# A change to a kernel

A Trainium2 kernel in raw Bass. Each change is traced through the code before it is run; then its result is given, and at the end why.

## The inputs

From the reference program:

~~~python
kernel_name = 'mk_xattn_ffn_d4_seqx_r8_908b7e'
~~~

The reference program's inputs, by name, type and shape:

~~~text
x: float32 [4, 256, 128]
ctx_1024: float32 [4, 256, 128]
itok_BxS_0_7: int32 [4, 256]
itok_BxS_0_4092: int32 [4, 256]
mask_1x1xSxS2_bk1: bool [1, 1, 256, 256]
mask_BxS2_bf1: bool [4, 256]
L0_xattn_w_q: float32 [128, 1024]
L0_xattn_w_k: float32 [128, 1024]
L0_xattn_w_v: float32 [128, 1024]
L0_xattn_w_o: float32 [1024, 128]
L0_ffn_wqkv: float32 [2, 128, 1536]
L0_ffn_q_scale: float32 [2, 64]
L0_ffn_k_scale: float32 [2, 64]
L0_ffn_wo: float32 [2, 512, 128]
L0_ffn_ln_g: float32 [2, 128]
L0_ffn_ln_b: float32 [2, 128]
L0_ffn_w1: float32 [2, 128, 682]
L0_ffn_b1: float32 [2, 682]
L0_ffn_w2: float32 [2, 341, 128]
L0_ffn_b2: float32 [2, 128]
L1_xattn_g_x: float32 [128]
L1_xattn_b_x: float32 [128]
L1_xattn_g_l: float32 [128]
L1_xattn_b_l: float32 [128]
L1_xattn_Wq: float32 [128, 1024]
L1_xattn_Wkv: float32 [128, 2048]
L1_xattn_Wout: float32 [1024, 128]
L1_xattn_g_o: float32 [128]
L1_xattn_b_o: float32 [128]
L1_ffn_router_w: float32 [8, 128]
L1_ffn_w_fc: float32 [8, 512, 128]
L1_ffn_w_proj: float32 [8, 128, 512]
L1_ffn_shared_fc: float32 [512, 128]
L1_ffn_shared_proj: float32 [128, 512]
L2_xattn_Wqj: float32 [128, 128]
L2_xattn_Wkj: float32 [128, 128]
L2_xattn_Wvj: float32 [128, 128]
L2_xattn_Wqi: float32 [128, 128]
L2_xattn_Wki: float32 [128, 128]
L2_xattn_Wvi: float32 [128, 128]
L2_xattn_Wout: float32 [128, 128]
L2_xattn_gain: float32 []
L2_xattn_council_weights: float32 [2]
L2_ffn_router_w: float32 [4, 128]
L2_ffn_rn_g: float32 [128]
L2_ffn_rn_b: float32 [128]
L2_ffn_w1: float32 [4, 128, 256]
L2_ffn_ln_g: float32 [4, 256]
L2_ffn_ln_b: float32 [4, 256]
L2_ffn_w2: float32 [4, 256, 128]
L2_ffn_on_g: float32 [128]
L2_ffn_on_b: float32 [128]
L3_ffn_attn_nw: float32 [128]
L3_ffn_attn_nb: float32 [128]
L3_ffn_wg: float32 [128, 8]
L3_ffn_inter_w: float32 [8, 128, 512]
L3_ffn_inter_b: float32 [8, 512]
L3_ffn_output_w: float32 [8, 512, 128]
L3_ffn_output_b: float32 [8, 128]
L3_ffn_res_inter_w: float32 [128, 512]
L3_ffn_res_inter_b: float32 [512]
L3_ffn_res_output_w: float32 [512, 128]
L3_ffn_res_output_b: float32 [128]
L3_ffn_res_coef: float32 [128, 2]
~~~

## The kernel

This version passes the check below. Parts that the changes do not touch are left out, as marked.

~~~python
import numpy as np
import concourse.bass as bass
from concourse import mybir
from contextlib import ExitStack
F32 = mybir.dt.float32
BF16 = mybir.dt.bfloat16
I32 = mybir.dt.int32
U32 = mybir.dt.uint32
U8 = mybir.dt.uint8
ALU = mybir.AluOpType
ACT = mybir.ActivationFunctionType
AX = mybir.AxisListType
B, S, D = 4, 256, 128
P = 128
NT = S // P
# ... lines 16 to 18 left out
DH = 64
H16, H8 = 16, 8
BANK = 512
# ... lines 22 to 26 left out
MASKED = -1.0e30
LN_EXP = "natural_log_exp_and_others"
def linker(engine, sem):
    count = [0]
    def link(ins):
        count[0] += 1
        ins.then_inc(sem, 1)
        engine.wait_ge(sem, count[0])
    return link
class Net:
# ... lines 37 to 43 left out
    def signals(self, n):
        return self.pool[:n]
    def end_phase(self):
        self.nc.all_engine_barrier(sems_to_clear=range(self.pool[0].num, self.pool[-1].num + 1))
def dve_stats(nc, link, net, rows, n, eps, var_ready):
    for t in range(n):
        last = nc.vector.bn_stats(net.stats[:, t, :], rows(t))
    link(last)
    for t in range(n):
        last = nc.vector.bn_aggr(net.mv[:, t, :], net.stats[:, t, :])
    link(last)
    nc.vector.tensor_scalar(net.veps[:, 0:n], net.mv[:, 0:n, 1], eps, None, ALU.add).then_inc(var_ready, 1)
def act_rsqrt_seed(nc, act, link, net, n, var_ready, k, seed_ready):
    act.wait_ge(var_ready, k)
    link(nc.scalar.activation(net.lnv[:, 0:n], net.veps[:, 0:n], ACT.Ln))
    nc.scalar.activation(net.seed[:, 0:n], net.lnv[:, 0:n], ACT.Exp, scale=-0.5).then_inc(seed_ready, 1)
def dve_rsqrt(nc, dve, link, net, n, seed_ready, k, out, factor=1.0):
    dve.wait_ge(seed_ready, k)
    y, v, t = net.seed[:, 0:n], net.veps[:, 0:n], net.nwt[:, 0:n]
    link(nc.vector.scalar_tensor_tensor(t, y, -0.5 * factor, y, ALU.mult, ALU.mult))
    link(nc.vector.tensor_tensor(t, t, v, ALU.mult))
    link(nc.vector.scalar_tensor_tensor(out, t, 1.5 * factor, y, ALU.add, ALU.mult))
def dve_normalise(nc, net, out, rows, n):
    for t in range(n):
        last = nc.vector.tensor_scalar(out(t), rows(t), net.mv[:, t, 0:1], net.rstd[:, t:t + 1],
                                       ALU.subtract, ALU.mult)
    return last
def pe_projections(nc, pe, net, tiles, banks, tile_ready, emptied, first=0):
    for j, products in enumerate(tiles):
        if j >= banks:
            pe.wait_ge(emptied[j % 2], (j - banks) // 2 + 1)
        for a, b, stationary, moving in products:
            last = nc.tensor.matmul(net.ps[:, (j + first) % banks, a:b], stationary, moving, start=True, stop=True)
        last.then_inc(tile_ready, 1)
def empty_projections(nc, engine, copy, net, outs, banks, which, tile_ready, emptied, first=0):
    for j, out in enumerate(outs):
        if j % 2 == which:
            engine.wait_ge(tile_ready, j + 1)
            copy(out, net.ps[:, (j + first) % banks, :]).then_inc(emptied[which], 1)
def evac_counts(n):
    return ((n + 1) // 2, n // 2)
class PairAttention:
    CHUNK = 256
    def __init__(self, net, pairs, mask, qT, kT, v, scale, out, sems, banks=(0, 2, 4, 6), act_copies_out=True):
        self.act_copies_out = act_copies_out
        self.net, self.pairs, self.mask, self.qT, self.kT, self.v, self.scale, self.out = net, pairs, mask, qT, kT, v, scale, out
# ... lines 90 to 92 left out
        segments = pairs[0][1]
        self.ns = len(segments)
        self.cols = [sum(end for _, _, end in segments[:i]) for i in range(self.ns)]
        self.blocks, self.products, at = [], [], 0
# ... lines 97 to 103 left out
        self.steps = len(pairs) + 3
# ... lines 105 to 108 left out
    def keys(self, i):
        _, first, end = self.pairs[0][1][i]
# ... lines 111 to 113 left out
    def pe_scores(self, nc, pe, s):
        ns = self.ns
        where, segments = self.pairs[s]
# ... lines 117 to 119 left out
        for n, (i, a) in enumerate(chunks):
            qt, first, end = segments[i]
# ... lines 122 to 128 left out
        net = self.net
# ... lines 130 to 132 left out
        for src, dst in self.blocks:
# ... lines 134 to 136 left out
        net = self.net
# ... lines 138 to 142 left out
        for k, at, n, q in self.products:
# ... lines 144 to 147 left out
    def pe(self, nc, pe, between=lambda s, part: None, first=0, steps=None, before_scores=lambda s: None, before_values=lambda p: None):
# ... lines 149 to 170 left out
    def act(self, nc, act, between=lambda s, part: None, first=0, steps=None, before_out=lambda p: None):
        net, ns, n = self.net, self.ns, len(self.pairs)
        for s in range(first, steps or self.steps):
# ... lines 174 to 188 left out
            if 0 <= u < 2 * n:
# ... lines 190 to 192 left out
                nc.scalar.copy(net.probsT[:, u % 4, 0:self.width], net.ps[:, self.turn_bank + u % 2, 0:self.width]).then_inc(self.act_copied, 1)
            between(s, 2)
    def dve_invert(self, nc, dve, u):
        net, ns = self.net, self.ns
# ... lines 197 to 199 left out
        nc.vector.reciprocal(net.recip[:, u % 4, 0:ns], net.sums[:, u % 4, 0:ns]).then_inc(self.inverted, 1)
    def dve(self, nc, dve, between=lambda s, part: None, first=0, steps=None):
        net, n = self.net, len(self.pairs)
        for s in range(first, steps or self.steps):
            if 0 <= 2 * s - 1 < 2 * n:
                self.dve_invert(nc, dve, 2 * s - 1)
            if 0 <= s < n:
                where, segments = self.pairs[s]
# ... lines 208 to 229 left out
    def pool(self, nc, pool, between=lambda s, part: None, first=0, steps=None):
        net, n = self.net, len(self.pairs)
        for s in range(first, steps or self.steps):
            for part, u in ((0, 2 * s - 1), (2, 2 * s)):
                if 0 <= u < 2 * n:
                    pool.wait_ge(self.inverted, u + 1)
                    for i in range(self.ns):
                        x = net.probs[:, u % 4, self.keys(i)]
                        nc.gpsimd.tensor_scalar(x, x, net.recip[:, u % 4, i:i + 1], 1.0, ALU.mult, ALU.mult).then_inc(self.normed, 1)
                between(s, part)
def at_end(step_done):
    return lambda s, part: step_done(s) if part == 2 else None
def head_rows(h):
    return slice(DH * (h % 2), DH * (h % 2) + DH)
class OutProjection:
    def __init__(self, net, attn, qT, w, bank, result, of_pair, tile0=0):
        self.tile0 = tile0
        self.net, self.attn, self.qT, self.w, self.bank, self.result = net, attn, qT, w, bank, result
# ... lines 248 to 250 left out
    def products(self, nc, pe, a, b):
        for i, (p, c, t) in enumerate(self.jobs[a:b], a):
            if i == a or p != self.jobs[i - 1][0]:
                pe.wait_ge(self.attn.out_copied, p + 1)
# ... lines 255 to 257 left out
    def step_done(self, nc, pe, step):
        part = step - self.attn.out_start()
        if 0 <= part < 3:
            self.products(nc, pe, self.emitted, self.early * (part + 1) // 3)
            self.emitted = self.early * (part + 1) // 3
    def finish(self, nc, pe):
        self.products(nc, pe, self.emitted, len(self.jobs)).then_inc(self.result, 1)
def batch_rows(net):
    return net.x_all[:, bass.ds(net.batch * NT, NT), :]
def last_batch_rows(net, ap):
    return ap[:, bass.ds(net.batch * NT, NT), :]
def batch_columns(net, ap):
# ... lines 270 to 352 stand in the diff
    nc = net.nc
    (dve_link, act_link, cleared, zT_turned, zT_ready, qk_ready, rows_copied, squares_ready, cos_done, summed, sin_ready, front_var,
     front_seed, added, rotated, qk_turned, q_copied, k_copied, v_ready, v_copied, o_ready, z_ready, shifted, mlp_var,
     mlp_seed, rows_ready, hT_turned, hT_ready, gate_in, gated, hidden_ready, mlp_ready, z_done, *att) = net.signals(43)
    m = net.local
    half = slice(D // 2, D)
    HPS = H8 // 2
    S0, T0, PV, MLP, FRONT = 0, 2, 4, 5, 6
    FRONT_COLS, MLP_COLS = slice(0, 16 * NT), slice(16 * NT, 16 * NT + NT)
# ... lines 362 to 370 left out
    attn = PairAttention(net, [((i, hp), [(0, 0, P), (1, P // 2, S)]) for i in range(SLOTS) for hp in range(HPS)], net.band,
# ... lines 372 to 376 left out
    first, steps = -HPS - 1, HPS * SLOTS + 7
# ... lines 378 to 380 left out
    def seed(act, link, cols, var_ready, i, seed_ready):
        act.wait_ge(var_ready, i + 1)
        link(nc.scalar.activation(net.lnv[:, cols], net.veps[:, cols], ACT.Ln))
        nc.scalar.activation(net.seed[:, cols], net.lnv[:, cols], ACT.Exp, scale=-0.5).then_inc(seed_ready, 1)
    def newton(dve, link, cols, seed_ready, i, out, factor=1.0):
# ... lines 386 to 392 left out
    with nc.Block() as block:
        @block.tensor
        def _(pe):
            def turn_z(i):
                if i >= 1:
                    pe.wait_ge(q_copied, NT * i)
                if layer(i) == 1:
                    pe.wait_ge(z_done, i - B + 1)
# ... lines 401 to 403 left out
            def project_qk(i, t):
                if t == 0:
                    pe.wait_ge(zT_ready, 2 * (i + 1))
                    if i >= 1:
                        pe.wait_ge(k_copied, NT * i)
                    if i % B == 0:
                        pe.wait_ge(net.wf_loaded, net.wf_count * (layer(i) + 1))
# ... lines 411 to 417 left out
                last.then_inc(qk_ready, 1)
            def project_v(i):
                pe.wait_ge(cos_done, NT * (i + 1))
                if i >= 3:
                    pe.wait_ge(hidden_ready, len(HC) * (i - 2))
                for t in range(NT):
                    nc.tensor.matmul(net.ps[:, FRONT + t, :], m["hT"][:, i % 2, t * P:(t + 1) * P], weights(i)["qkv"][:, 2 * BANK:3 * BANK],
                                     start=True, stop=True).then_inc(v_ready, 1)
            def turn_qk(i, t):
                pe.wait_ge(rotated, NT * i + t + 1)
                if t == 0:
                    pe.wait_ge(v_copied, NT * (i + 1))
# ... lines 430 to 437 left out
            def project_out(i):
                pe.wait_ge(attn.out_copied, HPS * (i + 1))
# ... lines 440 to 445 left out
                last.then_inc(o_ready, 1)
# ... lines 447 to 476 left out
            def between(s, part):
                for step, at, piece in ((7, 0, project_out), (7, 2, shift_rows), (8, 2, turn_h), (9, 1, hidden), (10, 0, project_mlp),
                                        (-5, 2, turn_z), (-4, 0, lambda i: project_qk(i, 0)), (-4, 2, lambda i: project_qk(i, 1)),
                                        (-2, 1, project_v), (-2, 2, lambda i: turn_qk(i, 0)), (-1, 0, lambda i: turn_qk(i, 1))):
                    i = slot(s, part, step, at)
                    if i is not None:
                        piece(i)
# ... lines 484 to 492 left out
        def _(act):
# ... lines 494 to 497 left out
            def rows(i, t):
# ... lines 499 to 502 left out
                src = net.ps[:, FRONT:FRONT + 2, :].rearrange("p b n -> p (b n)")
# ... lines 504 to 509 left out
            def copy_v(i):
                for t in range(NT):
                    act.wait_ge(v_ready, NT * i + t + 1)
                    nc.scalar.copy(m["v"][:, i % 2, t, :], net.ps[:, FRONT + t, :]).then_inc(v_copied, 1)
# ... lines 514 to 524 left out
            def between(s, part):
# ... lines 526 to 537 left out
        def _(pool):
            def times_sin(i, t):
# ... lines 540 to 544 left out
                sin = net.sin_t[:, layer(i), t, :, :]
# ... lines 546 to 553 left out
            def between(s, part):
                for step, at, piece in ((-4, 0, lambda i: times_sin(i, 0)), (-4, 2, lambda i: add_sin(i, 0)), (-4, 2, lambda i: times_sin(i, 1)),
                                        (-3, 0, lambda i: add_sin(i, 1))):
                    i = slot(s, part, step, at)
                    if i is not None:
                        piece(i)
            attn.pool(nc, pool, between, first, steps)
        @block.vector
        def _(dve):
# ... lines 563 to 591 left out
                nc.vector.tensor_copy(m["kT"][:, i % 2, :, t * P:(t + 1) * P],
                                      net.ps[:, FRONT + 1, :].rearrange("p (m s) -> p m s", m=HPS)).then_inc(k_copied, 1)
            def add_output(i):
                dve.wait_ge(o_ready, i + 1)
                nc.vector.tensor_tensor(z(i), z(i), net.ps[:, MLP, 0:S].rearrange("p (t d) -> p t d", d=D), ALU.add).then_inc(z_ready, 1)
# ... lines 597 to 628 left out
            def between(s, part):
# ... lines 630 to 639 left out
def dve_norm_rows(nc, dve, link, net, src, out, n, eps, var_ready, seed_ready, k):
    dve_stats(nc, link, net, src, n, eps, var_ready)
    dve_rsqrt(nc, dve, link, net, n, seed_ready, k, net.rstd[:, 0:n])
    return dve_normalise(nc, net, out, src, n)
def spread(ap, n):
    return ap.unsqueeze(2).to_broadcast([P, ap.shape[1], n])
def dve_top2(nc, dve, link, net, logits, ne, probs, exp_in, exp_out, k, guard, comb, t0=0, n=T):
# ... lines 647 to 656 left out
        last = nc.vector.max(top[:, t, :], probs[:, t, :])
    link(last)
    for t in range(n):
        last = nc.vector.max_index(idx[:, t, :], top[:, t, :], probs[:, t, :])
# ... lines 661 to 670 left out
        last = nc.vector.tensor_tensor(eq[:, c], eq[:, c], spread(w2[:, :, c], ne), ALU.mult)
    link(last)
    link(nc.vector.tensor_tensor(comb, eq[:, 0], eq[:, 1], ALU.add))
def rows_of(ap):
    return lambda t: ap[:, t, :]
def layer1_attention(net):
# ... lines 677 to 679 left out
    NORM_IN, NORM_OUT = 4, 6
    emptied = (act_emptied, dve_emptied)
    w = net.w1
    tiles, outs = [], []
# ... lines 684 to 687 left out
        tiles.append([(0, BANK, w["kv"][:, m * P:(m + 1) * P], net.kv_in[:])])
        outs.append(net.kT[:, m, :])
    for t in range(4):
        for half in range(2):
            tiles.append([(0, BANK, net.kv_in[:, t * P:(t + 1) * P], w["kv"][:, 1024 + half * BANK:1024 + (half + 1) * BANK])])
            outs.append(net.v[:, t, half * BANK:(half + 1) * BANK])
    late_counts, counts = evac_counts(len(tiles) - 4), evac_counts(len(tiles))
    attn = PairAttention(net, [(hp, [(t, 0, 2 * S)]) for t in range(NT) for hp in range(H16 // 2)], net.kmask_all,
# ... lines 696 to 700 left out
    project = OutProjection(net, attn, net.qT, w["o"], 7, o_ready, lambda p: (p % 8, [p // 8]))
    with nc.Block() as block:
        @block.tensor
        def _(pe):
# ... lines 705 to 712 left out
            def step_done(step):
                if step == 0:
                    for which in range(2):
                        pe.wait_ge(emptied[which], counts[which])
                project.step_done(nc, pe, step)
# ... lines 718 to 720 left out
        def _(pool):
            attn.pool(nc, pool)
        @block.scalar
        def _(act):
# ... lines 725 to 729 left out
            def step_done(step):
                if step == NORM_IN:
                    act_rsqrt_seed(nc, act, link, net, NT, var_ready, 1, seed_ready)
            attn.act(nc, act, at_end(step_done))
        @block.vector
        def _(dve):
# ... lines 736 to 741 left out
            def step_done(step):
                if step == NORM_IN:
                    dve_stats(nc, link, net, last_o, NT, 1e-5, var_ready)
                if step == NORM_OUT:
                    dve_rsqrt(nc, dve, link, net, NT, seed_ready, 1, net.rstd[:, 0:NT])
                    link(dve_normalise(nc, net, last_o, last_o, NT))
                    nc.vector.tensor_tensor(last_rows, last_rows, net.row("L1_g_o", 0).unsqueeze(1).to_broadcast([P, NT, D]), ALU.mult)
# ... lines 749 to 759 left out
def pe_turn_rows(nc, net, src, banks, turned, halves=range(T * P // BANK)):
# ... lines 761 to 764 left out
def prepare_layer1(net):
    nc = net.nc
    dve_link, act_link, loaded, var_ready, seed_ready, rows_ready, turned = net.signals(7)
# ... lines 768 to 784 left out
        def _(pe):
            pe_turn_rows(nc, net, net.cn_all, (0, 1), turned)
            pe.wait_ge(rows_ready, 1)
            pe_turn_rows(nc, net, hn, (2, 3), turned)
# ... lines 789 to 801 left out
        def _(dve):
            link = linker(dve, dve_link)
            link(dve_norm_rows(nc, dve, link, net, rows_of(net.x_all), rows_of(zr), T, 1e-5, var_ready, seed_ready, 1))
            dve_norm_rows(nc, dve, link, net, rows_of(zr), rows_of(hn), T, 1e-5, var_ready, seed_ready, 2).then_inc(rows_ready, 1)
            dve.wait_ge(loaded, 32)
            nc.vector.tensor_scalar(net.kmask_f[:].rearrange("p b s -> p (b s)"), m["kmask"].bitcast(U8), -MASKED, MASKED, ALU.mult, ALU.add)
    net.end_phase()
def layer1_experts(net):
# ... lines 810 to 813 left out
    z, zT, relu, hid = m["z"], m["zT"], m["relu"], m["hid"]
# ... lines 815 to 857 left out
        def _(sp):
            sp.dma_start(m["ids_i"], net.d["ids"].rearrange("b s -> (b s)").unsqueeze(0)).then_inc(loaded, 16)
            sp.dma_start(net.ptr_i[:].rearrange("p (b t) -> p b t", b=B), net.d["ptr"].rearrange("b p t -> p b t")).then_inc(loaded, 16)
# ... lines 861 to 910 left out
        def _(pool):
            nc.gpsimd.tensor_tensor(net.x_all, net.x_all, net.row("L1_b_o", 0).unsqueeze(1).to_broadcast([P, T, D]),
                                    ALU.add).then_inc(biased, 1)
# ... lines 914 to 951 left out
def layer2_attention(net):
# ... lines 953 to 957 left out
    emptied = (act_emptied, dve_emptied)
    z, zT, q, k, v, hot, junk, mix, mixT, meanT = (m[n] for n in ("z", "zT", "q", "k", "v", "hot", "junk", "mix", "mixT", "meanT"))
    ctxT = net.ctxT_all[:].rearrange("p b s -> p (b s)")
# ... lines 961 to 963 left out
    tiles, outs = [], []
# ... lines 965 to 976 left out
    counts = evac_counts(len(tiles))
# ... lines 978 to 990 left out
        def _(sp):
            d, wi, wo = net.d, net.fc, net.proj
            sp.dma_start(wi[:, NE3, :], d["res_in"]).then_inc(net.w3_res, 16)
            sp.dma_start(wo[:, NE3, :, :], d["res_out"]).then_inc(net.w3_res, 16)
            sp.dma_start(wi[:, 0:NE3, :], d["inter"]).then_inc(net.w3_experts, 16)
            sp.dma_start(wo[:, 0:NE3, :, :], d["output"]).then_inc(net.w3_experts, 16)
# ... lines 997 to 1041 left out
        def _(pool):
            pool.wait_ge(ptr_ready, 1)
            for t in range(T):
                nc.gpsimd.tensor_scalar(hot[:, 2, t, :], net.iota[:, 0:S], r["ptr"][:, 2, t:t + 1], None, ALU.is_equal).then_inc(hot_ready, 1)
# ... lines 1046 to 1151 left out
def layer2_experts(net):
# ... lines 1153 to 1156 left out
    z, hn, zT, hnT, hid, hidT, sums = (m[n] for n in ("z", "hn", "zT", "hnT", "hid_rows", "hidT", "sums"))
    comb = net.comb[:, :, 0:NE2]
    halves = T * P // BANK
    cut = lambda t, e: hid[:, t, e * H2:(e + 1) * H2]
    mine = {e: [(t, k) for t in range(T) for k in range(NE2) if (k < 2 or k == 2 and t % 2 == 1) == (e == "dve")] for e in ("dve", "act")}
    jobs = [(j, c) for j in range(halves) for c in range(2 * NE2)]
    with nc.Block() as block:
# ... lines 1164 to 1244 left out
        def _(pool):
            pool.wait_ge(rows_ready, 1)
            nc.gpsimd.tensor_tensor(net.x_all, net.x_all, net.row("L2_on_b", 0).unsqueeze(1).to_broadcast([P, T, D]),
                                    ALU.add).then_inc(biased, 1)
        @block.vector
        def _(dve):
# ... lines 1251 to 1278 left out
            for n in range(halves * NE2):
                j, e = divmod(n, NE2)
                dve.wait_ge(out_ready, n + 1)
                for t in range(4 * j, 4 * j + 4):
                    src = net.ps[:, 3 + n % 3, (t % 4) * P:(t % 4 + 1) * P]
# ... lines 1284 to 1297 left out
def layer3_attention(net):
# ... lines 1299 to 1305 left out
    z, zT, probs, probsT = m["z"], m["zT"], m["probs3"], m["probsT3"]
# ... lines 1307 to 1310 left out
        def _(sp):
            d = net.d
            sp.dma_start(net.before, d["before"]).then_inc(net.w3_gate, 16)
            sp.dma_start(net.gate_w, d["gate"]).then_inc(net.w3_gate, 16)
            sp.dma_start(net.w2f["in"][:], d["iota"]).then_inc(net.w3_gate, 16)
# ... lines 1316 to 1378 left out
def layer3_experts(net, out):
# ... lines 1380 to 1385 left out
    at, start = {}, 0
    for name, n in dict(hot=T * NE3 * CAP, take=NE3 * T * P, a=T * D, aT=T * P, z=T * D, res=4 * T * P, sent=NE3 * CAP,
                        eo=NE3 * D, inter=2 * 4 * CAP, slots=T * P, diag=T * P).items():
        at[name] = net.arena[:, start:start + n]
# ... lines 1390 to 1398 left out
    iota, before, gate_w = net.w2f["in"], net.before, net.gate_w
# ... lines 1400 to 1408 left out
    with nc.Block() as block:
        @block.sync
        def _(sp):
            for t in range(T):
                sp.wait_ge(final, t + 1)
                sp.dma_start(out[t // NT, (t % NT) * P:(t % NT + 1) * P, :], net.x_all[:, t, :]).then_inc(written, 16)
            sp.wait_ge(written, 16 * T)
        @block.tensor
        def _(pe):
# ... lines 1418 to 1435 left out
            mask = r["mask"]
# ... lines 1437 to 1514 left out
        def _(pool):
            pool.wait_ge(spread_copied, HALF)
            for e in range(NE3):
                nc.gpsimd.tensor_scalar(take[:, e, :], at["slots"], net.col("L3_slot", e), None, ALU.is_equal).then_inc(take_ready, 1)
        @block.vector
        def _(dve):
# ... lines 1521 to 1551 left out
            nc.vector.tensor_tensor(r["mask"][:], net.iota[:, 0:NE3].unsqueeze(1).to_broadcast([P, T, NE3]), spread(idxf[:, :, 0], NE3),
                                    ALU.is_equal).then_inc(mask_ready, 1)
# ... lines 1554 to 1576 left out
            for e in range(NE3):
                dve.wait_ge(expert_ready, e + 1)
                nc.vector.tensor_tensor(eo[:, e, :], net.ps[:, 4 + e % 2, 0:D], net.row("L3_ob", e), ALU.add).then_inc(expert_copied, 1)
            for t in range(T):
                dve.wait_ge(mixed, t + 1)
                nc.vector.scalar_tensor_tensor(net.x_all[:, t, :], net.ps[:, t % 4, 0:D], r["p8"][:, t, 0:1], net.x_all[:, t, :],
                                               ALU.mult, ALU.add).then_inc(final, 1)
    net.end_phase()
def load_local_weights(net, sp, l):
    d, w = net.d, net.wf[l]
    sp.dma_start(w["qkv"][:], d["L0_ffn_wqkv"][l, :, :]).then_inc(net.wf_loaded, 16)
    sp.dma_start(w["o"][:], d["L0_ffn_wo"][l, :, :].rearrange("(c p) n -> p c n", p=P)).then_inc(net.wf_loaded, 16)
    sp.dma_start(w["w1"][:], d["L0_ffn_w1"][l, :, :]).then_inc(net.wf_loaded, 16)
    for c, (c0, cn) in enumerate(HC):
        sp.dma_start(w["w2"][0:cn, c, :], d["L0_ffn_w2"][l, c0:c0 + cn, :]).then_inc(net.wf_loaded, 16)
def start(net):
    nc, d, m = net.nc, net.d, net.first
    dve_link, act_link, loaded, ctx_loaded, var_ready, seed_ready, rows_ready, turned = net.signals(8)
    halves = T * P // BANK
    with nc.Block() as block:
        @block.sync
        def _(sp):
            sp.dma_start(net.x_all, d["x"].rearrange("b (t p) d -> p (b t) d", p=P)).then_inc(loaded, 16)
            sp.dma_start(net.ident[:], d["ident"]).then_inc(loaded, 16)
            sp.dma_start(m["mask0_w"].rearrange("p (t k) -> p t k", t=NT), d["mask0"].rearrange("(t p) k -> p t k", p=P)).then_inc(loaded, 16)
            sp.dma_start(net.ctxT_all[:], d["ctxT"].rearrange("b d s -> d b s")).then_inc(ctx_loaded, 16)
            sp.dma_start(net.cn_all[:], d["ctx"].rearrange("b (t p) d -> p (b t) d", p=P)).then_inc(ctx_loaded, 16)
            for name in "qkv":
                sp.dma_start(net.w0[name][:], d["L0_xattn_w_" + name]).then_inc(net.w0_loaded, 16)
            sp.dma_start(net.w0["o"][:], d["L0_xattn_w_o"].rearrange("(c p) n -> p c n", p=P)).then_inc(net.w0_loaded, 16)
            for dst, name in ((m["band"], "band"), (m["causal"], "causal")):
                sp.dma_start(dst.rearrange("p (t k) -> p t k", t=NT), d[name].rearrange("(t p) k -> p t k", p=P)).then_inc(net.tables_loaded, 16)
            for dst, name in ((net.next_row, "next_row"), (net.next_tile, "next_tile")):
                sp.dma_start(dst[:], d[name]).then_inc(net.tables_loaded, 16)
            sp.dma_start(net.iota[:], d["iota"][:, 0:S]).then_inc(net.tables_loaded, 16)
            sp.dma_start(net.cols[:], d["cols"]).then_inc(net.tables_loaded, 16)
            sp.dma_start(net.rows[:], d["rows"]).then_inc(net.tables_loaded, 16)
            for table, name in ((net.cos_t, "cos"), (net.sin_t, "sin")):
                sp.dma_start(table[:, 0, :, :, :], d[name]).then_inc(net.tables_loaded, 16)
            load_local_weights(net, sp, 0)
        @block.tensor
        def _(pe):
            pe.wait_ge(rows_ready, 1)
            pe_turn_rows(nc, net, m["z"], (0, 1), turned)
        @block.scalar
        def _(act):
            nc.scalar.preload_act_table_set(LN_EXP)
            act_rsqrt_seed(nc, act, linker(act, act_link), net, T, var_ready, 1, seed_ready)
            for j in range(halves):
                act.wait_ge(turned, j + 1)
                nc.scalar.copy(net.zT_all[:, 2 * j:2 * j + 2, :].rearrange("p b s -> p (b s)"), net.ps[:, j, :])
        @block.vector
        def _(dve):
            link = linker(dve, dve_link)
            nc.vector.memset(net.x_padded[:, 0:NT, :], 0.0)
            nc.vector.memset(net.ones[:], 1.0)
            nc.vector.memset(net.ones_b[:], 1.0)
            nc.vector.memset(net.small["p4"][:], -1.0)
            nc.vector.memset(net.kmask[:], 0.0)
            dve.wait_ge(loaded, 48)
            dve_norm_rows(nc, dve, link, net, rows_of(net.x_all), rows_of(m["z"]), T, 1e-5, var_ready, seed_ready, 1).then_inc(rows_ready, 1)
# ... lines 1638 to 1683 stand in the diff
        assert start + size <= region.shape[1], (name, start + size, region.shape[1])
        at[name] = region[:, start:start + size]
        start += size
    return at
def program(nc, d, out):
    es = ExitStack()
    with es:
        net = Net(nc, es)
        net.d = d
        sb, sem = net.sb, net.sem
# ... lines 1694 to 1698 left out
        net.arena = arena
        at = carve(arena[:, 0:n_weights], weights)
        cut = lambda ap, c: ap.rearrange("p (c n) -> p c n", c=c)
        net.wf = [dict(qkv=at[f"wf_qkv{l}"], o=cut(at[f"wf_o{l}"], 4), w1=at[f"wf_1{l}"], w2=cut(at[f"wf_2{l}"], 3)) for l in range(2)]
        net.w1 = dict(q=at["w1q"], kv=at["w1kv"], o=cut(at["w1o"], 8))
        w0_region, work = arena[:, n_weights:n_weights + W0], arena[:, n_weights + W0:n_weights + W0 + WORK]
        w0 = carve(w0_region, dict(q=1024, k=1024, v=1024, o=1024))
        net.w0 = dict(q=w0["q"], k=w0["k"], v=w0["v"], o=cut(w0["o"], 8))
        att = carve(work, dict(probs=4 * BANK, probsT=4 * BANK, qT=8 * S, kT=16 * S, v=4096))
        net.qT, net.kT, net.v = cut(att["qT"], 8), cut(att["kT"], 8), cut(att["v"], 4)
        net.probs, net.probsT = cut(att["probs"], 4), cut(att["probsT"], 4)
        first = carve(att["v"][:, 2048:4096], dict(zT=T * P, band=NT * S, causal=NT * S))
        net.zT_all = cut(first["zT"], B)
        net.first = dict(z=cut(att["probs"][:, 0:T * D], T), band=first["band"], causal=first["causal"],
                         mask0_w=att["probsT"][:, 0:NT * S // 4].bitcast(I32))
        behind = carve(w0_region, dict(ctx=T * D, kv=B * 2 * S, kmask=B * S))
        net.ctx_all, net.kv_all, net.kmask_f = cut(behind["ctx"], T), cut(behind["kv"], B), cut(behind["kmask"], B)[0:1]
        norms = carve(att["kT"], dict(z=T * D, hn=T * D))
        net.prep1 = dict(kmask=att["qT"][0:1, 0:B * S // 4].bitcast(I32), **{n: cut(ap, T) for n, ap in norms.items()})
        both = sb("experts", [P, 2 * (NE1 + 1) * FF])
        experts = carve(both[:], dict(fc=(NE1 + 1) * FF, proj=(NE1 + 1) * 4 * D))
        net.fc, net.proj = cut(experts["fc"], NE1 + 1), experts["proj"].rearrange("p (e c d) -> p e c d", e=NE1 + 1, c=4)
# ... lines 1721 to 1726 stand in the diff
        by_slot = lambda ap, c: ap.rearrange("p (i c n) -> p i c n", i=2, c=c)
        net.local = dict(qT=by_slot(local["qT"], 4), kT=by_slot(local["kT"], 4), v=by_slot(local["v"], NT), qk=cut(local["qk"], NT),
                         out=cut(local["out"], 4), hn=cut(local["hn"], NT), hnT=local["hnT"], hT=cut(local["hT"], 2),
                         rot=cut(local["rot"], NT), gate=cut(local["gate"], 3), hid=cut(local["hid"], 3),
                         sin=cut(early["sin"], NT), squares=cut(early["squares"], NT))
        front, back = arena[:, 0:n_weights], arena[:, n_weights + T * D:n_weights + W0 + WORK]
        l1 = carve(back, dict(z=T * D, zT=T * P, relu=4 * BANK, hid=8 * BANK))
        l2_front = carve(front, dict(ids_i=B * S, ids_f=B * S, mix=8 * BANK, mixT=8 * BANK))
        l2_back = carve(back, dict(z=T * D, zT=T * P, q=2 * T * P, k=2 * T * P, v=T * 2 * D, hot=3 * T * S, junk=12 * S))
        f2 = carve(back, dict(z=T * D, zT=T * P, hn=T * D, hnT=T * P, sums=T * D, hidT=8 * T * P))
        l3 = carve(front, dict(probs=B * 3 * P, probsT=B * 3 * P))
        net.late = dict(z=cut(l1["z"], T), zT=l1["zT"], relu=cut(l1["relu"], 4), hid=l1["hid"].rearrange("p (a m s) -> p a m s", a=2, m=4),
                        ids_i=l2_front["ids_i"][0:1].bitcast(I32), ids_f=l2_front["ids_f"][0:1],
                        mix=l2_front["mix"].rearrange("p (a t l) -> p a t l", a=8, t=NT), mixT=cut(l2_front["mixT"], 8),
                        q=cut(l2_back["q"], 2), k=cut(l2_back["k"], 2), v=cut(l2_back["v"], T), junk=cut(l2_back["junk"], 12),
                        hot=l2_back["hot"].rearrange("p (w t l) -> p w t l", w=3, t=T), meanT=l2_back["z"],
                        hn=cut(f2["hn"], T), hnT=f2["hnT"], sums=cut(f2["sums"], T), hidT=cut(f2["hidT"], 8),
                        hid_rows=cut(front[:, 0:T * NE2 * H2], T), probs3=cut(l3["probs"], B), probsT3=cut(l3["probsT"], B))
        net.router1, net.router2 = sb("router1", [P, NE1]), sb("router2", [P, NE2])
        net.w2x = dict(q=sb("w2q", [P, 2, D]), k=sb("w2k", [P, 2, D]), v=sb("w2v", [P, 2 * D]), o=sb("w2o", [P, D]))
        net.w2f = dict([("in", sb("w2in", [P, NE2 * H2])), ("out", sb("w2out", [P, 2 * NE2, D]))])
        net.before, net.gate_w = net.w2f["out"][:, 0, :], net.w2f["out"][:, 1, 0:NE3 + 2]
        net.cols, net.rows = sb("cols", [P, d["cols"].shape[1]]), sb("rows", [P, d["rows"].shape[1]])
        net.col = lambda name, i: net.cols[:, COLS[name] + i:COLS[name] + i + 1]
        net.row = lambda name, i, n=D: net.rows[:, ROWS[name] + i * n:ROWS[name] + (i + 1) * n]
        net.band, net.causal, net.mask0 = (sb(n, [P, NT * S], BF16) for n in ("band", "causal", "mask0"))
        net.cos_t, net.sin_t = sb("cos_t", [P, 2, NT, 2, DH]), sb("sin_t", [P, 2, NT, 2, DH])
        net.ones, net.ones_b, net.iota = sb("ones", [P, P]), sb("ones_b", [P, P], BF16), sb("iota", [P, S])
        net.share, net.ident = sb("share", [P, 2]), sb("ident", [P, P])
        net.next_row, net.next_tile = sb("next_row", [P, P]), sb("next_tile", [P, P])
        net.x_padded, net.z_padded = sb("x_padded", [P, NT + T, D]), sb("z_padded", [P, NT + T, D])
        net.x_all, net.ctxT_all = net.x_padded[:, NT:NT + T, :], sb("ctxT_all", [P, B, S])
        net.ptr_i = sb("ptr_i", [P, T], I32)
        net.ctxT, net.zT = net.kv_in[:, 0:S], net.kv_in[:, S:2 * S]
        net.kmask, net.kmask_all = sb("kmask", [1, 2 * S], BF16), sb("kmask_all", [P, 2 * S], BF16)
# ... lines 1762 to 1767 left out
        net.small = dict(mx=sb("r_mx", [P, 16]), sm=sb("r_sm", [P, 16]), top=sb("r_top", [P, 8, 8]), idx=sb("r_idx", [P, 8, 8], U32),
                         idxf=sb("r_idxf", [P, 8, 8]), e=sb("r_e", [P, 8, 10]), p8=sb("r_p8", [P, 8, 8]), p4=sb("r_p4", [P, T, 8]),
                         w2=sb("r_w2", [P, T, 2])[:], eq=sb("r_eq", [P, 2, T, 8]), ptr=sb("r_ptr", [P, 4, T]), rel=sb("r_rel", [P, T]),
                         val=sb("r_val", [P, 6, T]), new=sb("r_new", [P, T]), any=sb("r_any", [P, T]), mask=sb("r_mask", [P, 8, 8]),
                         place=sb("r_place", [P, 8, 8]), **{"is": sb("r_is", [P, 5, T])})
        net.ps = es.enter_context(nc.psum_tensor("ps", [P, 8, BANK], F32))
        net.w0_loaded, net.w0_count = sem("w0_loaded"), 16 * 4
        net.tables_loaded, net.tables_count = sem("tables_loaded"), 16 * 9
        net.wf_loaded, net.wf_count = sem("wf_loaded"), 16 * 6
        net.w1_loaded, net.w1_count = sem("w1_loaded"), 16 * 3
        net.w1f_loaded, net.w1f_count = sem("w1f_loaded"), 16 * 3
# ... lines 1779 to 1788 stand in the diff
            net.batch = batch
            layer1_attention(net)
        layer1_experts(net)
        layer2_attention(net)
        layer2_experts(net)
        layer3_attention(net)
        layer3_experts(net, out)
def rotary_tables():
    half = np.arange(0, DH, 2, dtype=np.float32)
# ... lines 1798 to 1802 left out
    cos = np.concatenate([np.cos(angle), np.cos(angle)], -1)
    sin = np.concatenate([-np.sin(angle), np.sin(angle)], -1)
# ... lines 1805 to 1808 left out
ROWS = dict(q_scale=0, k_scale=128, L0_b2=256, L1_g_o=512, L1_b_o=640, L2_on_g=768, L2_on_b=896, council=1024, gain=1026,
# ... lines 1810 to 1825 left out
def packed_rows(a):
    row = np.zeros(ROWS["end"], np.float32)
# ... lines 1828 to 1832 left out
def laid_out(inputs):
    a = {k: np.asarray(v) for k, v in inputs.items()}
    c = np.ascontiguousarray
    cos, sin = rotary_tables()
# ... lines 1837 to 1871 left out
~~~

## The check

Each version is built for the chip and then run in the instruction-level simulator with its race detector on. The run must end, and the outputs must be finite and agree with the reference within bounds. A version can fail by a data race, a semaphore race, a deadlock, NaN or inf, wrong values, a read of memory that it has not written, or a refusal by the build. The simulator fills memory that was never written with NaN and refuses most reads of bytes that still belong to an earlier tile.

## Change 1, to the kernel above

~~~diff
--- before.py
+++ after.py
@@ -270,83 +270,143 @@
     return ap[:, bass.ds(net.batch, 1), :].rearrange("p b s -> p (b s)")
 def layer0_attention(net):
     nc = net.nc
-    (tile_ready, act_emptied, dve_emptied, ctxT_ready, zT_ready, o_ready, dve_link, act_link, var_ready, seed_ready,
-     *att) = net.signals(20)
-    NORM_IN, NORM_OUT, LAST_IN, LAST_OUT = 3, 4, 5, 6
-    emptied = (act_emptied, dve_emptied)
-    w = net.w0
-    tiles, outs = [], []
-    for m in range(0, 8, 2):
-        tiles.append([(i * S, (i + 1) * S, w["q"][:, (m + i) * P:(m + i + 1) * P], net.zT[:]) for i in range(2)])
-        outs.append(net.qT[:, m:m + 2, :])
-    for m in range(0, 8, 2):
-        tiles.append([(i * S, (i + 1) * S, w["k"][:, (m + i) * P:(m + i + 1) * P], net.ctxT[:]) for i in range(2)])
-        outs.append(net.kT[:, m:m + 2, 0:S])
-    n_qk = len(tiles)
-    for t in range(NT):
-        for half in range(2):
-            tiles.append([(0, BANK, net.ctxT[:, t * P:(t + 1) * P], w["v"][:, half * BANK:(half + 1) * BANK])])
-            outs.append(net.v[:, t, half * BANK:(half + 1) * BANK])
-    qk_counts, counts = evac_counts(n_qk), evac_counts(len(tiles))
-    attn = PairAttention(net, [(hp, [(0, 0, S), (1, 0, S)]) for hp in range(H16 // 2)], net.mask0,
-                         lambda hp, j, qt: net.qT[head_rows(j), hp, qt * P:(qt + 1) * P],
-                         lambda hp, j, a, b: net.kT[head_rows(j), hp, a:b],
-                         lambda hp, j, k: net.v[:, k, (2 * hp + j) * DH:(2 * hp + j + 1) * DH],
-                         lambda hp, j, qt: -DH ** -0.5, lambda hp, segments: net.qT[:, hp, :], att, act_copies_out=False)
-    project = OutProjection(net, attn, net.qT, w["o"], 7, o_ready, lambda p: (p, range(NT)))
+    (dve_link, act_link, qk_ready, qk_copied, v_ready, v_copied, o_ready, x_added, var_ready, seed_ready, shares_in, shares_out,
+     *att) = net.signals(22)
+    w, m = net.w0, net.cross0
+    HP, RING, OUT, QK, V = H16 // 2, 4, 5, 6, 7
+    N = B * HP
+    LAST = HP + 3
+    attn = PairAttention(net, [(p, [(0, 0, S), (1, 0, S)]) for p in range(N)], net.mask0,
+                         lambda p, j, qt: m["qk"][head_rows(j), p % RING, qt * P:(qt + 1) * P],
+                         lambda p, j, a, b: m["qk"][head_rows(j), p % RING, S + a:S + b],
+                         lambda p, j, k: m["v"][:, p % RING, k, j * DH:(j + 1) * DH],
+                         lambda p, j, qt: -DH ** -0.5, lambda p, segments: m["out"][:, p % RING, :], att, banks=(0, 1, 2, 4))
+    first, steps = -3, N + 6
+    norms = [(k, b) for s in range(steps) for b in range(B) for k, at in (("ctx", HP * b), ("x", HP * b + LAST)) if at == s]
+    turn_of = {norm: n + 1 for n, norm in enumerate(norms)}
+    def rows_in(k, b):
+        return rows_of((net.cn_all if k == "ctx" else net.x_all)[:, b * NT:(b + 1) * NT, :])
+    def rows_out(k, b):
+        return rows_in(k, b) if k == "ctx" else rows_of(net.z_padded[:, NT + b * NT:NT + (b + 1) * NT, :])
+    def starting(s):
+        return [(k, b) for k, b in norms if s == HP * b + (0 if k == "ctx" else LAST)]
     with nc.Block() as block:
-        @block.vector
-        def _(dve):
-            nc.vector.tensor_copy(net.ctxT[:], batch_columns(net, net.ctxT_all)).then_inc(ctxT_ready, 1)
-            empty_projections(nc, dve, nc.vector.tensor_copy, net, outs, 8, 1, tile_ready, emptied, 2)
-            link = linker(dve, dve_link)
-            tile = lambda ap: lambda t: ap[:, bass.ds(net.batch * NT + t, 1), :].rearrange("p t d -> p (t d)")
-            last_x, last_z = tile(net.x_padded), tile(net.z_padded)
-            ctx = [net.cn_all[:, bass.ds(net.batch * NT + t, 1), :].rearrange("p t d -> p (t d)") for t in range(NT)]
-            def step_done(step):
-                if step == NORM_IN:
-                    dve_stats(nc, link, net, lambda t: ctx[t], NT, 1e-5, var_ready)
-                if step == NORM_OUT:
-                    dve_rsqrt(nc, dve, link, net, NT, seed_ready, 1, net.rstd[:, 0:NT])
-                    dve_normalise(nc, net, lambda t: ctx[t], lambda t: ctx[t], NT)
-                if step == LAST_IN:
-                    dve_stats(nc, link, net, last_x, NT, 1e-5, var_ready)
-                if step == LAST_OUT:
-                    dve_rsqrt(nc, dve, link, net, NT, seed_ready, 2, net.rstd[:, 0:NT])
-                    dve_normalise(nc, net, last_z, last_x, NT)
-            attn.dve(nc, dve, at_end(step_done))
-            dve.wait_ge(o_ready, 1)
-            x = batch_rows(net)
-            nc.vector.tensor_tensor(x, x, net.ps[:, 7, 0:S].rearrange("p (t d) -> p t d", d=D), ALU.add)
+        @block.sync
+        def _(sp):
+            d = net.d
+            sp.wait_ge(net.wf_loaded, net.wf_count)
+            load_local_weights(net, sp, 1)
+            sp.dma_start(net.w1["q"], d["L1_xattn_Wq"]).then_inc(net.w1_loaded, 16)
+            sp.dma_start(net.w1["kv"], d["L1_xattn_Wkv"]).then_inc(net.w1_loaded, 16)
+            sp.dma_start(net.w1["o"], d["L1_xattn_Wout"].rearrange("(c p) n -> p c n", p=P)).then_inc(net.w1_loaded, 16)
+        @block.tensor
+        def _(pe):
+            pe.wait_ge(net.w0_loaded, net.w0_count)
+            def project_qk(p):
+                b, hp = divmod(p, HP)
+                if p >= 1:
+                    pe.wait_ge(qk_copied, p)
+                nc.tensor.matmul(net.ps[:, QK, 0:S], w["q"][:, hp * P:(hp + 1) * P], net.zT_all[:, b, :], start=True, stop=True)
+                nc.tensor.matmul(net.ps[:, QK, S:2 * S], w["k"][:, hp * P:(hp + 1) * P], net.ctxT_all[:, b, :],
+                                 start=True, stop=True).then_inc(qk_ready, 1)
+            def project_v(p):
+                b, hp = divmod(p, HP)
+                if p >= 1:
+                    pe.wait_ge(v_copied, p)
+                for t in range(NT):
+                    last = nc.tensor.matmul(net.ps[:, V, t * P:(t + 1) * P], net.ctxT_all[:, b, t * P:(t + 1) * P],
+                                            w["v"][:, hp * P:(hp + 1) * P], start=True, stop=True)
+                last.then_inc(v_ready, 1)
+            def project_out(p):
+                b, hp = divmod(p, HP)
+                pe.wait_ge(attn.out_copied, p + 1)
+                if hp == 0 and b >= 1:
+                    pe.wait_ge(x_added, b)
+                for t in range(NT):
+                    last = nc.tensor.matmul(net.ps[:, OUT, t * P:(t + 1) * P], m["out"][:, p % RING, t * P:(t + 1) * P], w["o"][:, hp, :],
+                                            start=hp == 0 and t == 0, stop=hp == HP - 1 and t == NT - 1)
+                if hp == HP - 1:
+                    last.then_inc(o_ready, 1)
+            def between(s, part):
+                if part == 0 and 0 <= s < N:
+                    project_v(s)
+                if part == 0 and 0 <= s - 4 < N:
+                    project_out(s - 4)
+                if part == 2 and 0 <= s + 3 < N:
+                    project_qk(s + 3)
+            attn.pe(nc, pe, between, first, steps, lambda s: pe.wait_ge(qk_copied, s + 1), lambda p: pe.wait_ge(v_copied, p + 1))
         @block.scalar
         def _(act):
-            nc.scalar.copy(net.zT[:], batch_columns(net, net.zT_all)).then_inc(zT_ready, 1)
-            empty_projections(nc, act, nc.scalar.copy, net, outs, 8, 0, tile_ready, emptied, 2)
             link = linker(act, act_link)
-            def step_done(step):
-                if step == NORM_IN:
-                    act_rsqrt_seed(nc, act, link, net, NT, var_ready, 1, seed_ready)
-                if step == LAST_IN:
-                    act_rsqrt_seed(nc, act, link, net, NT, var_ready, 2, seed_ready)
-            attn.act(nc, act, at_end(step_done))
-        @block.tensor
-        def _(pe):
-            pe.wait_ge(ctxT_ready, 1)
-            pe.wait_ge(zT_ready, 1)
-            pe.wait_ge(net.w0_loaded, net.w0_count)
-            pe_projections(nc, pe, net, tiles, 8, tile_ready, emptied, 2)
-            for which in range(2):
-                pe.wait_ge(emptied[which], qk_counts[which])
-            def step_done(step):
-                if step == 0:
-                    for which in range(2):
-                        pe.wait_ge(emptied[which], counts[which])
-                project.step_done(nc, pe, step)
-            attn.pe(nc, pe, at_end(step_done))
-            project.finish(nc, pe)
+            def copy_qk(p):
+                act.wait_ge(qk_ready, p + 1)
+                nc.scalar.copy(m["qk"][:, p % RING, :], net.ps[:, QK, :]).then_inc(qk_copied, 1)
+            def between(s, part):
+                if part == 0 and 0 <= s + 2 < N:
+                    copy_qk(s + 2)
+                if part == 2:
+                    for norm in starting(s - 1):
+                        act_rsqrt_seed(nc, act, link, net, NT, var_ready, turn_of[norm], seed_ready)
+                    if s == HP + 2:
+                        act.wait_ge(shares_in, 1)
+                        nc.scalar.activation(net.share[:], net.share[:], ACT.Exp).then_inc(shares_out, 1)
+            attn.act(nc, act, between, first, steps)
         @block.gpsimd
         def _(pool):
             attn.pool(nc, pool)
+        @block.vector
+        def _(dve):
+            link = linker(dve, dve_link)
+            def copy_v(p):
+                dve.wait_ge(v_ready, p + 1)
+                nc.vector.tensor_copy(m["v"][:, p % RING, :, :].rearrange("p t n -> p (t n)"), net.ps[:, V, 0:NT * P]).then_inc(v_copied, 1)
+            def add_output(b):
+                dve.wait_ge(o_ready, b + 1)
+                x = net.x_all[:, b * NT:(b + 1) * NT, :]
+                nc.vector.tensor_tensor(x, x, net.ps[:, OUT, 0:S].rearrange("p (t d) -> p t d", d=D), ALU.add).then_inc(x_added, 1)
+                dve.wait_ge(x_added, b + 1)
+            def tables(step):
+                first = net.first
+                share, scratch = net.share[:], net.rstd[:, 16:20]
+                if step == 0:
+                    dve.wait_ge(net.tables_loaded, net.tables_count)
+                    link(nc.vector.reduce_max(scratch[:, 0:1], net.row("council", 0, 2), AX.X))
+                    nc.vector.tensor_scalar(share, net.row("council", 0, 2), scratch[:, 0:1], None, ALU.subtract).then_inc(shares_in, 1)
+                elif step == 1:
+                    mask, src = net.causal, first["causal"]
+                    nc.vector.tensor_scalar(mask[:, 0:P], src[:, 0:P], MASKED, None, ALU.mult)
+                    nc.vector.tensor_scalar(mask[:, P:P + S], src[:, S:2 * S], MASKED, None, ALU.mult)
+                elif step == 2:
+                    mask, src = net.band, first["band"]
+                    nc.vector.tensor_scalar(mask[:, 0:P], src[:, 0:P], MASKED, None, ALU.mult)
+                    nc.vector.tensor_scalar(mask[:, P:P + S], src[:, S:2 * S], MASKED, None, ALU.mult)
+                elif step == 3:
+                    dve.wait_ge(shares_out, 1)
+                    link(nc.vector.reduce_sum(scratch[:, 1:2], share, AX.X))
+                    link(nc.vector.reciprocal(scratch[:, 2:3], scratch[:, 1:2]))
+                    nc.vector.tensor_scalar(share, share, scratch[:, 2:3], None, ALU.mult)
+                elif step < 8:
+                    l, a = ((1, 0), (1, 1), (0, 0), (0, 1))[step - 4]
+                    row = net.row(("q_scale", "k_scale")[a], l, DH).unsqueeze(1).to_broadcast([P, NT, DH])
+                    cos, sin, cos0, sin0 = (table[:, n, :, a, :] for n in (l, 0) for table in (net.cos_t, net.sin_t))
+                    nc.vector.tensor_tensor(cos, cos0, row, ALU.mult)
+                    nc.vector.tensor_tensor(sin[:, :, 0:32], sin0[:, :, 0:32], row[:, :, 32:64], ALU.mult)
+                    nc.vector.tensor_tensor(sin[:, :, 32:64], sin0[:, :, 32:64], row[:, :, 0:32], ALU.mult)
+            def between(s, part):
+                if part == 0:
+                    for k, b in starting(s - 2):
+                        dve_rsqrt(nc, dve, link, net, NT, seed_ready, turn_of[k, b], net.rstd[:, 0:NT])
+                        dve_normalise(nc, net, rows_out(k, b), rows_in(k, b), NT)
+                if part == 2:
+                    if 0 <= s < N:
+                        copy_v(s)
+                    if s >= LAST and (s - LAST) % HP == 0:
+                        add_output((s - LAST) // HP)
+                    for k, b in starting(s):
+                        dve_stats(nc, link, net, rows_in(k, b), NT, 1e-5, var_ready)
+                    if HP <= s < 2 * HP:
+                        tables(s - HP)
+            attn.dve(nc, dve, between, first, steps)
     net.end_phase()
 SLOTS = 2 * B
 def local_layers(net):
@@ -1638,46 +1698,6 @@
             nc.vector.tensor_scalar(net.mask0[:], m["mask0_w"].bitcast(U8), MASKED, None, ALU.mult)
             dve.wait_ge(ctx_loaded, 32)
     net.end_phase()
-def prepare_tables(net):
-    nc, d, m = net.nc, net.d, net.first
-    table_link, act_link, var_ready, seed_ready, shares_in, shares_out = net.signals(6)
-    with nc.Block() as block:
-        @block.sync
-        def _(sp):
-            sp.wait_ge(net.wf_loaded, net.wf_count)
-            load_local_weights(net, sp, 1)
-            sp.dma_start(net.w1["q"], d["L1_xattn_Wq"]).then_inc(net.w1_loaded, 16)
-            sp.dma_start(net.w1["kv"], d["L1_xattn_Wkv"]).then_inc(net.w1_loaded, 16)
-            sp.dma_start(net.w1["o"], d["L1_xattn_Wout"].rearrange("(c p) n -> p c n", p=P)).then_inc(net.w1_loaded, 16)
-        @block.scalar
-        def _(act):
-            act_rsqrt_seed(nc, act, linker(act, act_link), net, NT, var_ready, 1, seed_ready)
-            act.wait_ge(shares_in, 1)
-            nc.scalar.activation(net.share[:], net.share[:], ACT.Exp).then_inc(shares_out, 1)
-        @block.vector
-        def _(dve):
-            link = linker(dve, table_link)
-            last = slice((B - 1) * NT, B * NT)
-            dve_norm_rows(nc, dve, link, net, rows_of(net.x_all[:, last, :]), rows_of(net.z_padded[:, B * NT:(B + 1) * NT, :]), NT, 1e-5,
-                          var_ready, seed_ready, 1)
-            dve.wait_ge(net.tables_loaded, net.tables_count)
-            link(nc.vector.reduce_max(net.recip[:, 0, 0:1], net.row("council", 0, 2), AX.X))
-            nc.vector.tensor_scalar(net.share[:], net.row("council", 0, 2), net.recip[:, 0, 0:1], None, ALU.subtract).then_inc(shares_in, 1)
-            for mask, src in ((net.causal, m["causal"]), (net.band, m["band"])):
-                nc.vector.tensor_scalar(mask[:, 0:P], src[:, 0:P], MASKED, None, ALU.mult)
-                nc.vector.tensor_scalar(mask[:, P:P + S], src[:, S:2 * S], MASKED, None, ALU.mult)
-            for l in (1, 0):
-                for a, name in enumerate(("q_scale", "k_scale")):
-                    row = net.row(name, l, DH).unsqueeze(1).to_broadcast([P, NT, DH])
-                    cos, sin, cos0, sin0 = (table[:, n, :, a, :] for n in (l, 0) for table in (net.cos_t, net.sin_t))
-                    nc.vector.tensor_tensor(cos, cos0, row, ALU.mult)
-                    nc.vector.tensor_tensor(sin[:, :, 0:32], sin0[:, :, 0:32], row[:, :, 32:64], ALU.mult)
-                    nc.vector.tensor_tensor(sin[:, :, 32:64], sin0[:, :, 32:64], row[:, :, 0:32], ALU.mult)
-            dve.wait_ge(shares_out, 1)
-            link(nc.vector.reduce_sum(net.recip[:, 1, 0:1], net.share[:], AX.X))
-            link(nc.vector.reciprocal(net.recip[:, 2, 0:1], net.recip[:, 1, 0:1]))
-            nc.vector.tensor_scalar(net.share[:], net.share[:], net.recip[:, 2, 0:1], None, ALU.mult)
-    net.end_phase()
 def carve(region, sizes):
     at, start = {}, 0
     for name, size in sizes.items():
@@ -1721,6 +1741,8 @@
         early = carve(both[:], dict(sin=NT * 2 * BANK, squares=NT * 2 * BANK, spare=2 * NT * 2 * BANK, cn=T * D))
         net.cn_all = cut(early["cn"], T)
         net.kv_in = sb("kv_in", [P, 2 * S])
+        cross = carve(att["kT"], dict(qk=4 * 2 * S, v=4 * NT * P, out=4 * S))
+        net.cross0 = dict(qk=cut(cross["qk"], 4), v=cross["v"].rearrange("p (r t n) -> p r t n", r=4, t=NT), out=cut(cross["out"], 4))
         local = {**carve(w0_region, dict(kT=2 * 4 * S, v=2 * NT * BANK)), **carve(att["qT"], dict(qT=2 * 4 * S)),
                  **carve(att["kT"], dict(qk=NT * 2 * BANK, out=4 * S, hn=NT * D, hnT=S, hT=2 * S)),
                  **carve(att["v"], dict(rot=NT * 2 * BANK, gate=3 * S, hid=3 * S))}
@@ -1779,10 +1801,7 @@
         net.w2_loaded, net.w2_count = sem("w2_loaded"), 16 * 7
         net.w3_res, net.w3_gate, net.w3_experts = sem("w3_res"), sem("w3_gate"), sem("w3_experts")
         start(net)
-        with nc.Fori(0, B) as batch:
-            net.batch = batch
-            layer0_attention(net)
-        prepare_tables(net)
+        layer0_attention(net)
         local_layers(net)
         prepare_layer1(net)
         with nc.Fori(0, B) as batch:
~~~

### Trace

1. Hunks in order.
   - `layer0_attention` is rewritten from a per-batch body into one software pipeline over N = 32 pairs (4 batches × 8 head pairs). It uses `net.cross0` rings qk, v and out, 4 deep each. PSUM banks are OUT 5, QK 6, V 7, with attention `banks=(0, 1, 2, 4)`. It takes 22 semaphores, steps -3..37.
   - It absorbs the weight DMAs, the mask, rotary and council tables, and the row norms.
   - `prepare_tables` is deleted.
   - `net.cross0` is carved from `att["kT"]`.
   - The `Fori` over batches around layer 0 becomes one call.

2. Space and signals. `att["kT"]` holds 16*S = 4096 elements. The carve takes qk 4*2*256 = 2048, v 4*2*128 = 1024 and out 4*256 = 1024, which is exactly 4096, so `assert start + size <= region.shape[1]` holds. The named signals are 12 and 22-12 = 10 remain for `att`. The old body had 20-10 = 10, and the local phase has 43-33 = 10. The count agrees.

3. Do the rings overlap live bytes? `zT_all`, `band` and `causal` sit in the upper half of `att["v"]`; nothing in the new phase writes `net.v`. `m["z"]` sits in `att["probs"]`, last read by PE in `start`, before its `end_phase` barrier. `mask0_w` sits in `att["probsT"]` and is consumed in `start` by `nc.vector.tensor_scalar(net.mask0[:], ...)`. No overlap.

4. QK path, first trips. PE at s=-3, part 2, runs `project_qk(0)` with no wait. ACT at s=-2, part 0, runs `copy_qk(0)` on `qk_ready` 1. PE at s=-2, part 2, runs `project_qk(1)`, waiting `qk_copied` 1. Scores of pair 0 wait `qk_copied` 1. Middle, p=12: projected at PE step 9, copied at ACT step 10, scored at PE step 11. Last, p=31: projected at 28, copied at 29. Bank 6 is never rewritten before its copy, since `pe.wait_ge(qk_copied, p)` stands first.

5. Can `copy_qk(4)` overwrite slot 0 while scores 0 read it? It waits `qk_ready` 5, raised by `project_qk(4)` at PE step 1 part 2, after the scores of pair 0 at step -1. The Trainium skill's tensor engine page says matmuls start and complete in program order, so that count proves the scores are finished.

6. V path. `project_v(p)` runs at PE step p with `wait_ge(v_copied, p)`; DVE copies p at step p, part 2. Values of p wait `v_copied` p+1. For slot reuse, p=4 overwrites the data of pair 0. The default step count `len(pairs) + 3` puts the values of pair p no later than step p+2, so pair 0 is finished at PE step 2, before `project_v(4)` at step 4. The increment comes from the later matmul. The two V matmuls with `start=True` use disjoint columns and accumulate nothing, so the cleared bits do no harm.

7. Output path. `project_out(p)` runs at step p+4 and waits `attn.out_copied` p+1. Out slot p%4 is rewritten only after the values of p+4, at step p+5 or p+6, behind `project_out(p)` on PE. The values of p+4 come late enough only if they follow `project_out(p)` at step p+4, and they do.

8. Accumulation in bank 5. `start=hp == 0 and t == 0` clears the bank once. The t=1 matmul of hp 0 finds clear bits and overwrites; later matmuls add. This is the idiom the Trainium skill's PSUM page allows for disjoint columns. Batch 1 starts at p=8, step 12, and waits `x_added` 1. DVE adds batch 0 at s=11, part 2, after `o_ready` 1 from p=7 at PE step 11, part 0. For b=3: p=31 at step 35, add at step 35. The order closes.

9. Norms. ctx norms start at 0, 8, 16, 24 and x norms at 11, 19, 27, 35, so `turn_of` runs 1..8 in the order c0, c1, x0, c2, x1, c3, x2, x3. ctx1 at 8, x0 at 11 and ctx2 at 16 agree. Each has stats at s, seed on ACT at s+1 and rsqrt on DVE at s+2. The nearest two, 8 and 11, leave 10 < 11, so `veps`, `seed` and `mv` are not shared. The last rsqrt falls at 37, within `range(-3, 38)`. `add_output` waits its own `x_added` before the stats read x, which closes the same-engine read after write.

10. Cycle between engines? DVE at s=2, part 0, waits the seed from ACT s=1, part 2, which needs `var_ready` from DVE s=0. DVE s=11 `tables(3)` waits `shares_out`, given by ACT at s=10, part 2, on `shares_in` from DVE s=8. PE step 12, part 0, waits DVE step 11, whose `o_ready` came at PE step 11, part 0. Each of these waits points to an earlier step or part.

11. Tables. Step 0 waits `tables_loaded` before any row, mask or rotary read. Scratch is `net.rstd[:, 16:20]`, apart from columns 0:2 of the norms; `recip` could not be kept because attention now runs beside it. The width of `rstd` is left out. The local phase's column slices reach 16*NT+NT = 34 in the sibling tiles, which is compatible with a wide one. Rotary order is l=1 (steps 4, 5) and then l=0 in place (6, 7), so layer 1 reads the unscaled table. `share` is linked through reduce and reciprocal.

12. Removed waits. The old PE waits on `ctxT_ready` and `zT_ready` guarded copies that no longer exist. PE now reads `zT_all` and `ctxT_all` directly; the first is written by ACT in `start`, the second is awaited by DVE with `ctx_loaded` 32, both before the barrier. `w0_loaded` is still awaited. `wf_loaded` is awaited before the second load increments it. The w1 and wf destinations lie in `arena[:, 0:n_weights]`, outside w0 and work.

13. Is any old write lost? The old batch 0 also normalised the zero padding into `z_padded[:, 0:NT]`; now only `NT + b*NT` onward is written. That padding served the one-batch-late indexing. Whether the local phase reads it is in left-out lines; the printed names show only per-slot rows, so no unwritten read is shown.

14. Attention banks. `turn_bank + u % 2` gives 2 and 3. Local has S0, T0, PV = 0, 2, 4 and MLP 5, so scores in 0 and 1 and values in 4 match `(0, 1, 2, 4)`. Width 512 fits one bank. The score bank lines are left out; nothing printed contradicts this.

15. Weighing. No printed line gives a fault. The riskiest new access is the reuse of ring slots written by ACT and DVE and read by PE, closed by `qk_ready` and `v_ready` raised on later matmuls. The remaining doubts are the `rstd` width, the score banks and the unwritten pad. The forecast is that this version runs to its end with agreeing outputs.

Verdict before the run: it passes the check (chance of passing: 79 in 100).

### Result

The version read memory that it had not written, or went out of bounds.

~~~text
RuntimeError: Attempt to read data for sbuf tensor z_padded (id: 32) accessed memory that's uninitialized
~~~

## Trying a fix

The message says that an access to `z_padded` read memory never written. In the old `layer0_attention`, batch 0 started at tile `net.batch * NT + t` of `x_padded`, so `dve_normalise` put normalised zeros in `z_padded[:, 0:NT]`. The new `rows_out` starts at tile `NT + b * NT`, and no printed line of `layer0_attention` now writes the pad. Step 13 saw that lost write but dismissed it. The likely reader is `dve_stats` over `last_o` in `layer1_attention`: `last_batch_rows` starts at tile 0 for batch 0, though the definition of `last_o` is left out. A repair can supply zeros before any reader. `start` already clears the pad of `x_padded` and ends with a barrier. Only this pad showed the same slip in the printed lines.

~~~diff
--- before.py
+++ after.py
@@ -1690,4 +1690,5 @@
             link = linker(dve, dve_link)
             nc.vector.memset(net.x_padded[:, 0:NT, :], 0.0)
+            nc.vector.memset(net.z_padded[:, 0:NT, :], 0.0)
             nc.vector.memset(net.ones[:], 1.0)
             nc.vector.memset(net.ones_b[:], 1.0)
~~~

The memset gives `z_padded[:, 0:NT]` the zeros that normalising a zero row gave before, and the barrier in `end_phase` orders it before every later phase. It adds no semaphore count and no space, and the pipeline writes only tiles from `NT` on. The remaining risk is a second fault that the first one hid, in the left-out readers or the later phases; it looks small. Chance of passing: 90 in 100.

The patched version passed the check.

The run confirms that the unwritten pad of `z_padded` was the fault, and the check met no second one; the patched version was not run on a chip. The patch cures it, gives up no overlap and keeps the whole pipeline. It leaves the `x_padded` memset, whose only printed reader, `last_x`, is gone. The reader named in the cause is a guess at left-out lines, and the run does not settle it.

## Why change 1 failed

The rule comes from the check: a version can fail by a read of memory that it has not written. A padded buffer whose pad is read therefore needs a writer for its pad as well as for its data.

`z_padded` has NT + T = 10 tiles. Before the change the loop's batches wrote tiles 0 to 7 and `prepare_tables` wrote tiles 8 and 9, so all ten were covered without any memset of `z_padded`. The rewrite stores tiles 2 to 9 only.

On a chip the read would take whatever SBUF held. Whether that alters the result depends on the reader, so harm is unclear.

The trace in hindsight. Step 13 found the very place but dismissed it, saying that the pad "served the one-batch-late indexing". That accounts for the old layer 0 alone. The new code still stores at offset NT, and the printed helper `last_batch_rows` still takes `bass.ds(net.batch * NT, NT)`, which in batch 0 selects tiles 0 and 1 of a padded buffer. The removal of one late loop did not show that the pad had lost its readers. The statement that printed names "show only per-slot rows" rested on no printed read of `z_padded`, and the step asked only about the local phase, although the layer 1 loop over batches comes later.

The surviving memset of `x_padded` was a further sign, since its only printed reader was the deleted `last_x`. Step 15 listed the pad as a doubt but forecast a pass.

Step 6 also miscounts. With `self.steps = len(pairs) + 3`, the last step is n + 2, so pair n - 1 may finish at its own step + 3, not + 2. Pair 0 is then done by step 3, still before `project_v(4)` at step 4. The "p+5 or p+6" in step 7 has to widen to p+7 in the same way.

To carry over. When a loop indexed one batch late is rewritten with direct indices, list the tiles each version writes in every padded buffer, compare them with the tiles that later phases read, and follow any initial memset through the removed code to the pad it used to fill. An initialisation left without a reader may mean that a later buffer has lost its writer.
